# A change to a kernel

A Trainium2 kernel in Tile for eight cores. Each change is traced through the code before it is run; then its result is given, and at the end why.

## The inputs

From the reference program:

~~~python
kernel_name = 'mk_cond_seq_d2_seqx_r2_dd6e07'
~~~

The reference program's inputs, by name, type and shape, before any split over the cores:

~~~text
x: bfloat16 [8, 1024, 512]
cond_2048: bfloat16 [8, 1024]
mask_BxS_ff1: bfloat16 [8, 1024]
L0_cond_norm_w: bfloat16 [512]
L0_cond_norm_b: bfloat16 [512]
L0_cond_q_w: bfloat16 [512, 512]
L0_cond_q_b: bfloat16 [512]
L0_cond_k_w: bfloat16 [512, 512]
L0_cond_k_b: bfloat16 [512]
L0_cond_v_w: bfloat16 [512, 512]
L0_cond_v_b: bfloat16 [512]
L0_cond_emb_w: bfloat16 [1024, 1024]
L0_cond_emb_b: bfloat16 [1024]
L0_cond_sb_norm_w: bfloat16 [512]
L0_cond_sb_norm_b: bfloat16 [512]
L0_cond_out_w: bfloat16 [512, 512]
L0_cond_out_b: bfloat16 [512]
L1_cond_ln_g: bfloat16 [512]
L1_cond_ln_b: bfloat16 [512]
L1_cond_ada_w: bfloat16 [1536, 1024]
L1_cond_ada_b: bfloat16 [1536]
L1_cond_in_proj_w: bfloat16 [2048, 512]
L1_cond_conv_w: bfloat16 [1024, 4]
L1_cond_conv_b: bfloat16 [1024]
L1_cond_x_proj_w: bfloat16 [96, 1024]
L1_cond_dt_proj_w: bfloat16 [1024, 64]
L1_cond_dt_proj_b: bfloat16 [1024]
L1_cond_A_log: bfloat16 [1024, 16]
L1_cond_D_param: bfloat16 [1024]
L1_cond_out_proj_w: bfloat16 [512, 1024]
~~~

## The kernel

This version passes the check below.

~~~python
import concourse.bass as bass
import concourse.tile as tile
from concourse import mybir
BF = mybir.dt.bfloat16
F32 = mybir.dt.float32
I32 = mybir.dt.int32
ALU = mybir.AluOpType
ACTF = mybir.ActivationFunctionType
AX = mybir.AxisListType
T = 1024
D = 512
H = 16
DI = 1024
N = 16
BLOCKS = [256, 256, 256, 256]
OFFS = [sum(BLOCKS[:i]) for i in range(len(BLOCKS))]
NB = len(BLOCKS)
TBM = 256
SAFE = 3600.0
BIG = 1.0e36
DA_LEAD = 3
R0, R1, R2 = 0.6, 2.0, 1.1
CB = 5
EV = 2
def input_shard_spec():
    ax = ("core_a", "core_b", "hbm")
    return {
        "x": (ax, None, None),
        "cond_2048": (ax, None),
        "mask_BxS_ff1": (ax, None),
    }
def kernel(tc, ins, outs):
    nc = tc.nc
    out_d = outs[0]
    V, S, G, PE, SY = nc.vector, nc.scalar, nc.gpsimd, nc.tensor, nc.sync
    from contextlib import ExitStack
    with ExitStack() as es:
        cp = es.enter_context(tc.sbuf_pool(name="const", bufs=1))
        at = es.enter_context(tc.sbuf_pool(name="attn", bufs=2))
        pS = es.enter_context(tc.tile_pool(name="pS", bufs=2, space=bass.MemoryType.PSUM))
        pB = es.enter_context(tc.tile_pool(name="pB", bufs=2, space=bass.MemoryType.PSUM))
        pY = es.enter_context(tc.tile_pool(name="pY", bufs=1, space=bass.MemoryType.PSUM))
        pG = es.enter_context(tc.tile_pool(name="pG", bufs=2, space=bass.MemoryType.PSUM))
        dr = es.enter_context(tc.tile_pool(name="dram", bufs=2, space=bass.MemoryType.DRAM))
        def gen(shape, dt, name):
            return pG.tile(shape, dt, name=name, tag="gen")
        rot = [0]
        def gen0(shape, dt, name):
            pool, tag = ((pG, "gen"), (pS, "S"), (pB, "b"))[rot[0] % 3]
            rot[0] += 1
            return pool.tile(shape, dt, name=name, tag=tag)
        def gen1(shape, dt, name):
            pool, tag = ((pG, "gen"), (pB, "b"))[rot[0] % 2]
            rot[0] += 1
            return pool.tile(shape, dt, name=name, tag=tag)
        def run(g):
            for _ in g:
                pass
        su_cm = tc.sbuf_pool(name="start", bufs=2)
        su = su_cm.__enter__()
        wk = su
        xs = su.tile([128, 8, D], BF, name="xs", bufs=1)
        x_r = ins["x"].rearrange("b (s p) d -> (b p) s d", p=128)
        vrow = su.tile([128, 3, 128], BF, name="vrow", bufs=1)
        V.memset(vrow[:].rearrange("p a c -> p (a c)"), 0.0)
        rows = {}
        def ld_rows(grp, items, eng):
            r0 = 0
            for k, n in items:
                rows[k] = (grp, r0, n)
                if k in ("cond_2048", "mask_BxS_ff1"):
                    eng.dma_start(out=vrow[r0:r0 + n, grp, :], in_=ins[k].rearrange("b (r c) -> (b r) c", c=128))
                elif k in ("L0_cond_q_b", "L0_cond_k_b"):
                    eng.dma_start(out=vrow[r0:r0 + 5, grp, 0:96], in_=ins[k][0:480].rearrange("(r c) -> r c", c=96))
                    eng.dma_start(out=vrow[r0 + 5:r0 + 6, grp, 0:32], in_=ins[k][480:512].rearrange("(r c) -> r c", c=32))
                else:
                    eng.dma_start(out=vrow[r0:r0 + n, grp, :], in_=ins[k].rearrange("(r c) -> r c", c=128))
                r0 += n
            return r0
        NR = [ld_rows(0, [("L0_cond_norm_w", 4), ("L0_cond_norm_b", 4)], S)]
        for s in range(4):
            SY.dma_start(out=xs[:, 2 * s:2 * s + 2, :], in_=x_r[:, 2 * s:2 * s + 2, :])
        NR.append(ld_rows(1, [("L0_cond_k_b", 6), ("L0_cond_q_b", 6), ("mask_BxS_ff1", 8)], G))
        wk_ = su.tile([128, 4, D], BF, name="wk_", bufs=1)
        S.dma_start(out=wk_[:], in_=ins["L0_cond_k_w"].rearrange("(k p) e -> p k e", p=128))
        wq_ = su.tile([128, 4, D], BF, name="wq_", bufs=1)
        S.dma_start(out=wq_[:], in_=ins["L0_cond_q_w"].rearrange("(k p) e -> p k e", p=128))
        wv = su.tile([128, 4, D], BF, name="wv", bufs=1)
        SY.dma_start(out=wv[:], in_=ins["L0_cond_v_w"].rearrange("(k p) e -> p k e", p=128))
        mrow = su.tile([128, T], BF, name="mrow", bufs=1)
        SY.dma_start(out=mrow[:], in_=ins["mask_BxS_ff1"].rearrange("b t -> (b t)").partition_broadcast(128))
        ident = cp.tile([128, 128], BF, name="ident")
        V.memset(ident[:], 1.0)
        G.affine_select(out=ident[:], in_=ident[:], pattern=[[1, 128]], base=0, channel_multiplier=-1,
                        compare_op=ALU.is_equal, fill=0.0)
        sel = cp.tile([128, TBM], BF, name="sel")
        V.memset(sel[:], 0.0)
        V.memset(sel[0:1, :], 1.0)
        vbrow = su.tile([128, D], BF, name="vbrow", bufs=1)
        V.memset(vbrow[:], 0.0)
        SY.dma_start(out=vbrow[0:1, :], in_=ins["L0_cond_v_b"].rearrange("(o e) -> o e", o=1))
        NR.append(ld_rows(2, [("cond_2048", 8), ("L0_cond_sb_norm_w", 4), ("L0_cond_sb_norm_b", 4), ("L0_cond_emb_b", 8),
                          ("L1_cond_ln_g", 4), ("L1_cond_ln_b", 4), ("L1_cond_ada_b", 12), ("L1_cond_D_param", 8)], G))
        embw = su.tile([128, 8, DI], BF, name="embw", bufs=1)
        ew_r = ins["L0_cond_emb_w"].rearrange("(k p) e -> p k e", p=128)
        for c in range(2):
            SY.dma_start(out=embw[:, 4 * c:4 * c + 4, :], in_=ew_r[:, 4 * c:4 * c + 4, :])
        wo = cp.tile([128, 4, D], BF, name="wo")
        SY.dma_start(out=wo[:], in_=ins["L0_cond_out_w"].rearrange("(k p) e -> p k e", p=128))
        obrow = cp.tile([128, D], BF, name="obrow")
        V.memset(obrow[:], 0.0)
        SY.dma_start(out=obrow[0:1, :], in_=ins["L0_cond_out_b"].rearrange("(o e) -> o e", o=1))
        cbrow = cp.tile([128, DI], BF, name="cbrow")
        G.memset(cbrow[:], 0.0)
        SY.dma_start(out=cbrow[0:1, :], in_=ins["L1_cond_conv_b"].rearrange("(o e) -> o e", o=1))
        cw = cp.tile([128, 8, 4], BF, name="cw")
        SY.dma_start(out=cw[:], in_=ins["L1_cond_conv_w"].rearrange("(e p) k -> p e k", p=128))
        al = cp.tile([128, 8, N], BF, name="al")
        SY.dma_start(out=al[:], in_=ins["L1_cond_A_log"].rearrange("(e p) n -> p e n", p=128))
        cbc = su.tile([128, DI], BF, name="cbc", bufs=1)
        SY.dma_start(out=cbc[:], in_=ins["cond_2048"].rearrange("b t -> (b t)").partition_broadcast(128))
        kT = cp.tile([98, 6, T], BF, name="kT")
        qT = cp.tile([96, 6, T], BF, name="qT")
        qz = cp.tile([98, H, TBM], BF, name="qz")
        V.memset(kT[0:96, 5, :], 0.0)
        V.memset(qT[0:96, 5, :], 0.0)
        G.memset(kT[96:98, :, :].rearrange("p h t -> p (h t)"), 0.0)
        G.memset(kT[96:97, :, :].rearrange("p h t -> p (h t)"), 1.0)
        G.memset(qz[:].rearrange("p h t -> p (h t)"), 0.0)
        G.memset(qz[96:98, :, :].rearrange("p h t -> p (h t)"), 1.0)
        czs = su.tile([16, T], BF, name="czs", bufs=1)
        V.memset(czs[:], 0.0)
        cz = dr.tile([16, T], BF, name="cz", tag="cz", bufs=1)
        SY.dma_start(out=cz[:], in_=czs[:])
        blk3 = su.tile([96, 3], BF, name="blk3", bufs=1)
        V.memset(blk3[:], 0.0)
        for a in range(3):
            V.memset(blk3[32 * a:32 * a + 32, a:a + 1], 1.0)
        ipns = []
        for e in range(4):
            ipn = su.tile([128, 4, D], BF, name="ipn", tag="ipn", bufs=4)
            SY.dma_start(out=ipn[:], in_=ins["L1_cond_in_proj_w"][512 * e:512 * e + 512, :].rearrange(
                "(j p) d -> p j d", p=128))
            ipns.append(ipn)
        def rstd_of(var_ap, n, name):
            v = at.tile([128, 8], F32, name=name + "_v", tag="rs_v")
            y = at.tile([128, 8], F32, name=name + "_y", tag="rs_y", bufs=4)
            t = at.tile([128, 8], F32, name=name + "_t", tag="rs_t")
            V.tensor_scalar(v[:, :n], var_ap, 1e-5, None, ALU.add)
            V.tensor_scalar(y[:, :n].bitcast(I32), v[:, :n].bitcast(I32), 1, None, ALU.arith_shift_right)
            V.tensor_scalar(y[:, :n].bitcast(I32), y[:, :n].bitcast(I32), -1.0, float(0x5F3759DF), ALU.mult, ALU.add)
            for _ in range(2):
                V.tensor_tensor(t[:, :n], y[:, :n], y[:, :n], ALU.mult)
                V.scalar_tensor_tensor(t[:, :n], t[:, :n], -0.5, v[:, :n], ALU.mult, ALU.mult)
                V.scalar_tensor_tensor(y[:, :n], t[:, :n], 1.5, y[:, :n], ALU.add, ALU.mult)
            return y
        ET = mybir.EngineType
        man = tc.manual_schedule(engines={ET.PE, ET.Activation, ET.DVE})
        man.__enter__()
        st = su.tile([128, 8, 6], F32, name="st0", bufs=1)
        mv0 = su.tile([128, 8, 2], F32, name="mv0", bufs=1)
        xh = su.tile([128, 8, D], BF, name="xh", bufs=1)
        xT = su.tile([128, 4, T], BF, name="xT", bufs=1)
        for c in range(2):
            for s in range(4 * c, 4 * c + 4):
                V.bn_stats(st[:, s, :], xs[:, s, :])
            for s in range(4 * c, 4 * c + 4):
                V.bn_aggr(mv0[:, s, :], st[:, s, :])
            rs0 = rstd_of(mv0[:, 4 * c:4 * c + 4, 1], 4, "ln0")
            for s in range(4 * c, 4 * c + 4):
                V.tensor_scalar(xh[:, s, :], xs[:, s, :], mv0[:, s, 0:1], rs0[:, s - 4 * c:s - 4 * c + 1],
                                ALU.subtract, ALU.mult)
        vc = cp.tile([128, 3, 52], F32, name="vc")
        def vec_group(grp, eng):
            vps = gen0([128, 128], BF, "vps")
            PE.transpose(vps[:], vrow[:, grp, :], ident[:])
            (eng.copy if eng is S else eng.tensor_copy)(vc[:, grp, 0:NR[grp]], vps[:, 0:NR[grp]])
        def vec(k):
            g, a, n = rows[k]
            return vc[:, g, a:a + n]
        nw, nb = vec("L0_cond_norm_w"), vec("L0_cond_norm_b")
        def x_tr(c):
            for k in range(4):
                pt = gen0([128, 4, 128], BF, "xTp")
                for s in range(4):
                    PE.transpose(pt[:, s, :], xh[:, 4 * c + s, 128 * k:128 * k + 128], ident[:])
                dst = xT[:, k, 512 * c:512 * c + 512]
                src = pt[:].rearrange("p s t -> p (s t)")
                if c == 0 or k % 2 == 0:
                    S.activation(dst, src, ACTF.Identity, bias=nb[:, k:k + 1], scale=nw[:, k:k + 1])
                else:
                    V.tensor_scalar(dst, src, nw[:, k:k + 1], nb[:, k:k + 1], ALU.mult, ALU.add)
        kb, qb = vec("L0_cond_k_b"), vec("L0_cond_q_b")
        def qk_proj(t, half):
            m = 96 if t < 5 else 32
            for w, o, which in ((wk_, kT, 0), (wq_, qT, 1)):
                ps = gen0([96, 512], F32, "qkp")
                for k in range(4):
                    PE.matmul(ps[0:m, :], w[:, k, 96 * t:96 * t + m], xT[:, k, 512 * half:512 * half + 512],
                              start=(k == 0), stop=(k == 3))
                dst = o[0:m, t, 512 * half:512 * half + 512]
                if which == 0:
                    S.activation(dst, ps[0:m, :], ACTF.Identity, bias=kb[0:m, t:t + 1])
                else:
                    V.tensor_scalar(dst, ps[0:m, :], qb[0:m, t:t + 1], None, ALU.add)
        va = cp.tile([128, 8, H, 33], BF, name="va")
        def v_proj(s):
            ps = gen0([128, 512], F32, "vp")
            for k in range(4):
                PE.matmul(ps[:], xT[:, k, 128 * s:128 * s + 128], wv[:, k, :], start=(k == 0), stop=False)
            PE.matmul(ps[:], sel[:, 0:128], vbrow[:], start=False, stop=True)
            src = ps[:].rearrange("p (h c) -> p h c", c=32)
            if s % 2 == 0:
                V.tensor_scalar(va[:, s, :, 0:32], src, mv_[:, s:s + 1], None, ALU.mult)
            else:
                S.activation(va[:, s, :, 0:32], src, ACTF.Copy, scale=mv_[:, s:s + 1])
            G.tensor_copy(va[:, s, :, 32:33], mw[:, s:s + 1].unsqueeze(2).broadcast_to((128, H, 1)))
        sqp = pY.tile([128, 2, 6, 8, 3], F32, name="sqp", tag="yps")
        sqs = {}
        def squares(t):
            for w, o in ((0, qT), (1, kT)):
                sq = sqs[t, w] = su.tile([96, T], BF, name="sq", tag="sq", bufs=3)
                if w == 0:
                    V.tensor_tensor(sq[:], o[0:96, t, :], o[0:96, t, :], ALU.mult)
                else:
                    S.activation(sq[:], o[0:96, t, :], ACTF.Square)
        def norms(t):
            for w in range(2):
                for s in range(8):
                    PE.matmul(sqp[:, w, t, s, :], sqs[t, w][:, 128 * s:128 * s + 128], blk3[:],
                              start=(t == 0 and w == 0 and s == 0), stop=True, skip_group_check=True)
        vec_group(0, S)
        x_tr(0)
        vec_group(1, V)
        for t in range(6):
            if t == 3:
                x_tr(1)
            qk_proj(t, 0)
        for t in range(6):
            qk_proj(t, 1)
            squares(t)
            if t > 0:
                norms(t - 1)
        mmax = cp.tile([128, 1], F32, name="mmax")
        V.reduce_max(mmax[:], mrow[:], AX.X)
        mw = cp.tile([128, 8], F32, name="mw")
        V.tensor_scalar(mw[:], vec("mask_BxS_ff1"), mmax[:], 1.0e6, ALU.subtract, ALU.mult)
        S.activation(mw[:], mw[:], ACTF.Exp)
        mv_ = cp.tile([128, 8], F32, name="mv_")
        V.tensor_tensor(mv_[:], mw[:], vec("mask_BxS_ff1"), ALU.mult)
        v_proj(0)
        norms(5)
        v_proj(1)
        mx = su.tile([128, 2], BF, name="mx", bufs=1)
        mxf = su.tile([128, 2], F32, name="mxf", bufs=1)
        V.reduce_max(mxf[:], sqp[:].rearrange("p w t s j -> p w (t s j)"), AX.X)
        V.tensor_scalar(mx[:], mxf[:], 1.01, None, ALU.mult)
        mxp = gen0([1, 2, 128], BF, "mxp")
        for w in range(2):
            PE.transpose(mxp[:, w, :], mx[:, w:w + 1], ident[:])
        mxa = su.tile([1, 2], F32, name="mxa", bufs=1)
        V.reduce_max(mxa[:], mxp[:], AX.X)
        flag = su.tile([1, 1], F32, name="flag", bufs=1)
        V.tensor_tensor(flag[:], mxa[:, 0:1], mxa[:, 1:2], ALU.mult)
        flagi = su.tile([1, 1], I32, name="flagi", bufs=1)
        V.tensor_scalar(flag[:], flag[:], SAFE, None, ALU.is_le)
        V.tensor_scalar(flagi[:], flag[:], -1.0, 1.0, ALU.mult, ALU.add)
        for s in range(2, 8):
            v_proj(s)
        vec_group(2, V)
        cb_ = cp.tile([128, 8], BF, name="cb_")
        cth = cp.tile([128, 8], F32, name="cth")
        chalf = cp.tile([128, 8], F32, name="chalf")
        ev = cp.tile([128, 8], F32, name="ev")
        s0 = {}
        def affine(name, wv_, bv_, sc, sh, half):
            a = cp.tile([128, 4], F32, name=name + "a")
            b = cp.tile([128, 4], F32, name=name + "b")
            t1 = cp.tile([128, 4], F32, name=name + "t")
            V.tensor_scalar(t1[:], sc, 1.0, None, ALU.add)
            V.tensor_tensor(a[:], wv_, t1[:], ALU.mult)
            V.tensor_tensor(b[:], bv_, t1[:], ALU.mult)
            V.tensor_tensor(b[:], b[:], sh, ALU.add)
            if half:
                V.tensor_scalar(a[:], a[:], 0.5, None, ALU.mult)
                V.tensor_scalar(b[:], b[:], 0.5, None, ALU.mult)
            return a, b
        cwf = cp.tile([128, 8, 4], F32, name="cwf")
        V.tensor_scalar(cwf[:], cw[:], 0.5, None, ALU.mult)
        cdg = cp.tile([128, 8, 4, 128], BF, name="cdg")
        ddg = cp.tile([128, 8, 128], BF, name="ddg")
        dpar = vec("L1_cond_D_param")
        for e in range(8):
            for k in range(4):
                G.tensor_scalar(cdg[:, e, k, :], ident[:], cwf[:, e, k:k + 1], 1.0, ALU.mult, ALU.mult)
            G.tensor_scalar(ddg[:, e, :], ident[:], dpar[:, e:e + 1], 1.0, ALU.mult, ALU.mult)
        nA = cp.tile([128, 8, N], F32, name="nA")
        S.activation(nA[:], al[:], ACTF.Exp)
        V.tensor_scalar(nA[:], nA[:], -1.0, None, ALU.mult)
        hl = cp.tile([128, 8, N], F32, name="hl")
        halo = cp.tile([128, 8, 3], BF, name="halo")
        G.memset(halo[:], 0.0)
        ybuf = {}
        nt_of = (6, 5, 5)
        def fill_q(t0, tb):
            for a in range(3):
                V.tensor_copy(qz[32 * a:32 * a + 32, a:a + 3 * nt_of[a] - 2:3, 0:tb],
                              qT[32 * a:32 * a + 32, 0:nt_of[a], t0:t0 + tb])
            SY.dma_start(out=qz[96:97, :, 0:tb], in_=cz[:, t0:t0 + tb].rearrange("(o h) t -> o h t", o=1))
        HG = 7
        def attn_prep(i):
            ybuf[i] = at.tile([128, 2, D], BF, name=f"y{i}", tag="y", bufs=1)
            fill_q(OFFS[i], BLOCKS[i])
        cur = {}
        def attn_unit(i, h, mg):
            tb = BLOCKS[i]
            ns, gm = tb // 128, 512 // tb
            hh = h % HG
            nh = min(HG, H - (h - hh))
            pool, tag = (pB, "b") if i == 0 and mg % 2 == 1 else (pS, "S")
            sp = pool.tile([128, gm, tb], F32, name="sps", tag=tag)
            for g in range(gm):
                m = gm * mg + g
                PE.matmul(sp[:, g, :], kT[:, h // 3, 128 * m:128 * m + 128], qz[:, h, 0:tb], start=True, stop=True)
            yield
            pe = at.tile([128, gm, tb], BF, name="pexp", tag="pexp", bufs=5)
            S.activation(pe[:], sp[:], ACTF.Exp)
            yield
            yield
            if hh == 0 and mg == 0:
                cur["ps"] = pY.tile([128, ns, HG, 33], F32, name="yps", tag="yps")
            yp = cur["ps"]
            for g in range(gm):
                m = gm * mg + g
                for s in range(ns):
                    PE.matmul(yp[:, s, hh, :], pe[:, g, 128 * s:128 * s + 128], va[:, m, h, :],
                              start=(hh == 0 and m == 0 and s == 0), stop=(m == 7), skip_group_check=True)
            if hh == nh - 1 and mg == 8 // gm - 1:
                h0 = h - hh
                y = ybuf[i]
                rd = at.tile([128, ns, HG], F32, name="rden", tag="rden")
                V.reciprocal(rd[:, :, 0:nh], yp[:, :, 0:nh, 32])
                for s in range(ns):
                    V.tensor_tensor(y[:, s, 32 * h0:32 * (h0 + nh)].rearrange("p (h c) -> p h c", c=32),
                                    yp[:, s, 0:nh, 0:32], rd[:, s, 0:nh].unsqueeze(2).broadcast_to((128, nh, 32)),
                                    ALU.mult)
        def attn_list(i):
            return [(i, h, mg) for h in range(H) for mg in range(BLOCKS[i] // 64)]
        man.__exit__(None, None, None)
        fv = nc.values_load(flagi[0:1, 0:1], min_val=0, max_val=1)
        with tc.If(fv > 0):
            mb = su.tile([1, T], F32, name="mb", bufs=1)
            V.tensor_scalar(mb[:], mrow[0:1, :], mmax[0:1, :], 1.0e6, ALU.subtract, ALU.mult)
            mbb = su.tile([1, T], BF, name="mbb", bufs=1)
            V.tensor_copy(mbb[:], mb[:])
            for t in range(6):
                SY.dma_start(out=kT[97:98, t, :], in_=mbb[:])
            V.memset(mw[:], 1.0)
            V.tensor_copy(mv_[:], vec("mask_BxS_ff1"))
            for s in range(8):
                v_proj(s)
            cm = su.tile([128, 8, 16], F32, name="cm", bufs=1)
            for i in range(4):
                fill_q(i * TBM, TBM)
                for s in range(2):
                    for h in range(H):
                        m2 = su.tile([128, 2], F32, name="m2", tag="m2")
                        for half in range(2):
                            sp = gen([128, 512], F32, "smx")
                            PE.matmul(sp[:], qz[:, h, 128 * s:128 * s + 128], kT[:, h // 3, 512 * half:512 * half + 512],
                                      start=True, stop=True)
                            V.reduce_max(m2[:, half:half + 1], sp[:], AX.X)
                        V.tensor_tensor(cm[:, 2 * i + s, h:h + 1], m2[:, 0:1], m2[:, 1:2], ALU.max)
            cmb = su.tile([128, 8, 16], BF, name="cmb", bufs=1)
            V.tensor_scalar(cmb[:], cm[:], -1.0, None, ALU.mult)
            for s in range(8):
                ct = gen([16, 128], BF, "ctp")
                PE.transpose(ct[:], cmb[:, s, :], ident[:])
                V.tensor_copy(czs[:, 128 * s:128 * s + 128], ct[:])
            SY.dma_start(out=cz[:], in_=czs[:])
        wip = cp.tile([128, 4, 2 * DI], BF, name="wip")
        def p_wip(e):
            pt = gen([128, 4, 128], BF, "wtp")
            for k in range(4):
                PE.transpose(pt[:, k, :], ipns[e // 4][:, e % 4, 128 * k:128 * k + 128], ident[:])
            dst = wip[:, :, 128 * e:128 * e + 128]
            V.tensor_scalar(dst, pt[:], 1.0 if e < 8 else 0.5, None, ALU.mult)
        wxp = cp.tile([128, 8, 96], BF, name="wxp")
        wdt = cp.tile([128, 8, 128], BF, name="wdt")
        wop = cp.tile([128, 8, D], BF, name="wop")
        adv = cp.tile([128, 12], F32, name="adv")
        ctb = su.tile([128, DI], BF, name="ctb", bufs=1)
        def p_cond():
            V.tensor_scalar(chalf[:], vec("cond_2048"), 0.5, None, ALU.mult)
            S.activation(cth[:], chalf[:], ACTF.Tanh)
            V.scalar_tensor_tensor(cb_[:], cth[:], 1.0, chalf[:], ALU.add, ALU.mult)
            S.activation(ctb[:], cbc[:], ACTF.Tanh, scale=0.5)
            V.scalar_tensor_tensor(ctb[:], ctb[:], 1.0, cbc[:], ALU.add, ALU.mult)
        def p_emb():
            eps_ = gen([128, 8], F32, "embps")
            for e in range(8):
                for k in range(8):
                    PE.matmul(eps_[:, e:e + 1], embw[:, k, 128 * e:128 * e + 128], cb_[:, k:k + 1],
                              start=(k == 0), stop=(k == 7))
            V.tensor_tensor(ev[:], eps_[:], vec("L0_cond_emb_b"), ALU.add)
            s0["ab"] = affine("s0", vec("L0_cond_sb_norm_w"), vec("L0_cond_sb_norm_b"), ev[:, 0:4], ev[:, 4:8], True)
        aws = {}
        def p_ada_ld(c):
            aw = su.tile([128, 2, DI], BF, name="aw", tag="aw", bufs=2)
            SY.dma_start(out=aw[:], in_=ins["L1_cond_ada_w"][256 * c:256 * c + 256, :].rearrange("(j p) c -> p j c", p=128))
            aws[c] = aw
        def p_ada(c, j):
            if j == 0:
                p_ada_ld(c)
            junk = su.tile([128, DI], BF, name="junk", bufs=1, tag="junk")
            e = 2 * c + j
            V.scalar_tensor_tensor(junk[:], aws[c][:, j, :], 0.5, ctb[:], ALU.mult, ALU.mult, accum_out=adv[:, e:e + 1])
            if e == 11:
                V.tensor_tensor(adv[:], adv[:], vec("L1_cond_ada_b"), ALU.add)
                s0["ab1"] = affine("s1", vec("L1_cond_ln_g"), vec("L1_cond_ln_b"), adv[:, 4:8], adv[:, 0:4], False)
        def p_small():
            nt = su.tile([96, DI], BF, name="xpn", bufs=1)
            SY.dma_start(out=nt[:], in_=ins["L1_cond_x_proj_w"][:, :])
            pt = gen([128, 8, 96], BF, "wtp2")
            for e in range(8):
                PE.transpose(pt[:, e, :], nt[:, 128 * e:128 * e + 128], ident[0:96, 0:96])
            V.tensor_copy(wxp[:], pt[:])
            nt = su.tile([128, 8, 128], BF, name="dtn", bufs=1)
            G.memset(nt[:].rearrange("p e r -> p (e r)"), 0.0)
            SY.dma_start(out=nt[:, :, 0:64], in_=ins["L1_cond_dt_proj_w"].rearrange("(e p) r -> p e r", p=128))
            SY.dma_start(out=nt[:, :, 96:97], in_=ins["L1_cond_dt_proj_b"].rearrange("(e p o) -> p e o", p=128, o=1))
            pt = gen([128, 8, 128], BF, "wtp3")
            for e in range(8):
                PE.transpose(pt[:, e, :], nt[:, e, :], ident[:])
            V.tensor_copy(wdt[:], pt[:])
            V.tensor_scalar(cbrow[:], cbrow[:], 0.5, None, ALU.mult)
        def p_wop(j):
            opn = su.tile([128, DI], BF, name="opn", tag="opn")
            SY.dma_start(out=opn[:], in_=ins["L1_cond_out_proj_w"][128 * j:128 * j + 128, :])
            V.tensor_scalar(opn[:], opn[:], adv[:, 8 + j:9 + j], None, ALU.mult)
            pt = gen([128, 8, 128], BF, "wtp4")
            for e in range(8):
                PE.transpose(pt[:, e, :], opn[:, 128 * e:128 * e + 128], ident[:])
            V.tensor_copy(wop[:, :, 128 * j:128 * j + 128], pt[:])
        prep = [p_cond, p_emb]
        prep += [lambda c=c, j=j: p_ada(c, j) for c in range(6) for j in range(2)]
        prep += [lambda e=e: p_wip(e) for e in range(16)]
        prep += [p_small]
        prep += [lambda j=j: p_wop(j) for j in range(4)]
        def attn_run(i, rate):
            attn_prep(i)
            yield
            todo, live, acc = attn_list(i), [], 0.0
            while todo or live:
                for g in list(live):
                    try:
                        next(g)
                    except StopIteration:
                        live.remove(g)
                acc += rate() if callable(rate) else rate
                while todo and acc >= 1.0:
                    acc -= 1.0
                    g = attn_unit(*todo.pop(0))
                    next(g)
                    live.append(g)
                yield
        done = k = 0
        with tc.manual_schedule(engines={ET.PE, ET.Activation}):
            for _ in attn_run(0, 1):
                k += 1
                want = min(len(prep), len(prep) * k // (16 * BLOCKS[0] // 64))
                while done < want:
                    prep[done]()
                    done += 1
        while done < len(prep):
            prep[done]()
            done += 1
        s0a, s0b = s0["ab"]
        s1a, s1b = s0["ab1"]
        B = {}
        su_cm.__exit__(None, None, None)
        wk = es.enter_context(tc.sbuf_pool(name="late", bufs=2, reuse_waits="tile"))
        def layer_norm(src, ns, name):
            stt = wk.tile([128, 2, 6], F32, name="st", tag="st")
            mv = wk.tile([128, 2, 2], F32, name="mv", tag="mv")
            for s in range(ns):
                V.bn_stats(stt[:, s, :], src[:, s, :])
                V.bn_aggr(mv[:, s, :], stt[:, s, :])
            rs = rstd_of(mv[:, 0:ns, 1], ns, name)
            yn = wk.tile([128, 2, D], BF, name="yn", tag="yn", bufs=1)
            for s in range(ns):
                V.tensor_scalar(yn[:, s, :], src[:, s, :], mv[:, s, 0:1], rs[:, s:s + 1], ALU.subtract, ALU.mult)
            return yn
        def together(gens):
            live = list(gens)
            while live:
                for g in list(live):
                    try:
                        next(g)
                    except StopIteration:
                        live.remove(g)
                if live:
                    yield
        def staggered(gens, gap):
            todo, live, n = list(gens), [], 0
            while todo or live:
                for g in list(live):
                    try:
                        next(g)
                    except StopIteration:
                        live.remove(g)
                if todo and n % gap == 0:
                    g = todo.pop(0)
                    try:
                        next(g)
                        live.append(g)
                    except StopIteration:
                        pass
                n += 1
                if todo or live:
                    yield
        early = [True]
        def genf(shape, dt, name):
            return gen1(shape, dt, name) if early[0] else gen(shape, dt, name)
        def tr4(src, ns, k, name):
            pt = genf([128, ns, 128], BF, name)
            for s in range(ns):
                PE.transpose(pt[:, s, :], src[:, s, 128 * k:128 * k + 128], ident[:])
            return pt[:].rearrange("p s t -> p (s t)")
        later = []
        cload, live_c = [], [0]
        def load_c():
            while cload and live_c[0] < CB:
                i, g, cd = cload.pop(0)
                tb = BLOCKS[i]
                ng = 1024 // tb
                Cb = wk.tile([128, ng, tb], BF, name="Cb", tag="Cb", bufs=CB)
                SY.dma_start(out=Cb[:].rearrange("p n t -> p (n t)"),
                             in_=cd[ng * g:ng * g + ng, :].rearrange("n t -> (n t)").partition_broadcast(128))
                B[i]["C"].append(Cb)
                live_c[0] += 1
        def front(i):
            tb = BLOCKS[i]
            ns, gp, ng = tb // 128, 512 // tb, 1024 // tb
            b = B[i] = dict(u={}, z={})
            x1 = b["x1"] = wk.tile([128, 2, D], BF, name="x1", tag="x1", bufs=3)
            SY.dma_start(out=x1[:, 0:ns, :], in_=x_r[:, OFFS[i] // 128:OFFS[i] // 128 + ns, :])
            yn = layer_norm(ybuf[i], ns, "lnb")
            hT = wk.tile([128, 4, tb], BF, name="hT", tag="hT")
            yield
            def l0t(k):
                ptf = tr4(yn, ns, k, "ynp")
                yield
                xh_ = wk.tile([128, tb], BF, name="xh_", tag="xh_")
                th = wk.tile([128, tb], BF, name="th", tag="th")
                S.activation(th[:], ptf, ACTF.Tanh, bias=s0b[:, k:k + 1], scale=s0a[:, k:k + 1])
                V.tensor_scalar(xh_[:], ptf, s0a[:, k:k + 1], s0b[:, k:k + 1], ALU.mult, ALU.add)
                yield
                V.scalar_tensor_tensor(hT[:, k, :], th[:], 1.0, xh_[:], ALU.add, ALU.mult)
            yield from staggered([l0t(k) for k in range(4)], 1)
            yield
            def l0b(s):
                ps = genf([128, D], F32, "ops")
                for k in range(4):
                    PE.matmul(ps[:], hT[:, k, 128 * s:128 * s + 128], wo[:, k, :], start=(k == 0), stop=False)
                PE.matmul(ps[:], sel[:, 0:128], obrow[:], start=False, stop=True)
                yield
                V.tensor_tensor(x1[:, s, :], ps[:], x1[:, s, :], ALU.add)
            yield from staggered([l0b(s) for s in range(ns)], 1)
            xn = layer_norm(x1, ns, "lnc")
            xnT = wk.tile([128, 4, tb], BF, name="xnT", tag="hT")
            yield
            def l1t(k):
                ptf = tr4(xn, ns, k, "xnp")
                yield
                if early[0]:
                    V.tensor_scalar(xnT[:, k, :], ptf, s1a[:, k:k + 1], s1b[:, k:k + 1], ALU.mult, ALU.add)
                else:
                    S.activation(xnT[:, k, :], ptf, ACTF.Identity, bias=s1b[:, k:k + 1], scale=s1a[:, k:k + 1])
            yield from staggered([l1t(k) for k in range(4)], 1)
            yield
            def inproj(ps, e0):
                for g in range(gp):
                    e = e0 + g
                    for k in range(4):
                        PE.matmul(ps[:, g, :], wip[:, k, 128 * e:128 * e + 128], xnT[:, k, :],
                                  start=(k == 0), stop=(k == 3))
            def inx(e0):
                xin = wk.tile([128, gp, tb + 3], BF, name="xin", tag="xin")
                ps = genf([128, gp, tb], F32, "ips")
                inproj(ps, e0)
                G.tensor_copy(xin[:, :, 0:3], halo[:, e0:e0 + gp, :])
                yield
                (V.tensor_copy if early[0] else S.copy)(xin[:, :, 3:tb + 3], ps[:])
                yield
                if i + 1 < NB:
                    G.tensor_copy(halo[:, e0:e0 + gp, :], xin[:, :, tb:tb + 3])
                pc = genf([128, gp, tb], F32, "cps")
                for g in range(gp):
                    e = e0 + g
                    for k in range(4):
                        PE.matmul(pc[:, g, :], cdg[:, e, k, :], xin[:, g, k:k + tb], start=(k == 0), stop=False)
                    PE.matmul(pc[:, g, :], cbrow[:, 128 * e:128 * e + 128], sel[:, 0:tb], start=False, stop=True)
                yield
                th = wk.tile([128, gp, tb], BF, name="thu", tag="thu")
                S.activation(th[:], pc[:], ACTF.Tanh)
                yield
                ut = wk.tile([128, gp, tb], BF, name="u", tag="u", bufs=6)
                V.scalar_tensor_tensor(ut[:], th[:], 1.0, pc[:], ALU.add, ALU.mult)
                for g in range(gp):
                    b["u"][e0 + g] = ut[:, g, :]
            yield from staggered([inx(e) for e in range(0, 8, gp)], 3 if i else 2)
            yield
            ps = genf([96, tb], F32, "xdp")
            for e in range(8):
                PE.matmul(ps[:], wxp[:, e, :], b["u"][e], start=(e == 0), stop=(e == 7))
            xd = wk.tile([128, tb], BF, name="xd", tag="xd")
            G.memset(xd[96:128, :], 1.0)
            yield
            V.tensor_copy(xd[0:96, :], ps[:])
            cd = dr.tile([16, tb], BF, name="cd", tag="cd", bufs=4)
            SY.dma_start(out=cd[:], in_=xd[80:96, :])
            yield
            b["C"] = []
            cload.extend((i, g, cd) for g in range(N // ng))
            def bdiag():
                bp = genf([128, ns, 128], BF, "btp")
                for s in range(ns):
                    PE.transpose(bp[:, s, :], xd[:, 128 * s:128 * s + 128], ident[:])
                yield
                Bt = wk.tile([128, ns, 16], BF, name="Bt", tag="Bt")
                V.tensor_copy(Bt[:], bp[:, :, 64:80])
                yield
                b["dB"] = {}
                for g in range(4):
                    for s in range(ns):
                        dB = wk.tile([128, 4, 128], BF, name="dB", tag="dB", bufs=16)
                        G.affine_select(out=dB[:], in_=Bt[:, s, 4 * g:4 * g + 4].unsqueeze(2).broadcast_to((128, 4, 128)),
                                        pattern=[[0, 4], [1, 128]], base=0, channel_multiplier=-1,
                                        compare_op=ALU.is_equal, fill=0.0)
                        b["dB"][g, s] = dB
                        yield
            def dtchain():
                zr = wk.tile([128, 8, tb], BF, name="zr", tag="zr", bufs=1)
                def dtp(e0):
                    ps = genf([128, gp, tb], F32, "dtp")
                    for g in range(gp):
                        PE.matmul(ps[:, g, :], wdt[:, e0 + g, :], xd[:], start=True, stop=True)
                    yield
                    (V.tensor_copy if early[0] else S.copy)(zr[:, e0:e0 + gp, :], ps[:])
                yield from staggered([dtp(e) for e in range(0, 8, gp)], 1)
                yield
                dt_ = b["dt"] = wk.tile([128, 8, tb], BF, name="dt_", tag="dt_")
                zf = zr[:].rearrange("p e t -> p (e t)")
                df = dt_[:].rearrange("p e t -> p (e t)")
                V.tensor_scalar(df, zf, 40.0, None, ALU.min)
                yield
                S.activation(df, df, ACTF.Exp)
                yield
                S.activation(df, df, ACTF.Ln, bias=1.0)
                yield
                yield
                V.tensor_tensor(df, df, zf, ALU.max)
                yield
                du = wk.tile([128, 8, tb], BF, name="du", tag="zr", bufs=1)
                if i > 0:
                    a0 = b["a0"] = wk.tile([128, 8, N], F32, name="a0", tag="a0")
                    G.tensor_tensor(a0[:], nA[:], dt_[:, :, 0:1].broadcast_to((128, 8, N)), ALU.mult)
                for e in range(8):
                    (G if i > 0 else V).tensor_tensor(du[:, e, :], dt_[:, e, :], b["u"][e], ALU.mult)
                    if e % 2 == 1 and i:
                        yield
                    if e == 1 and i > 0:
                        S.activation(a0[:], a0[:], ACTF.Exp)
                G.memset(dt_[:, :, 0:1], BIG)
                yield
                b["dT"] = wk.tile([128, ns, DI], BF, name="dT", tag="dT")
                def dtt(s):
                    pt = genf([128, 8, 128], BF, "dup")
                    for e in range(8):
                        PE.transpose(pt[:, e, :], du[:, e, 128 * s:128 * s + 128], ident[:])
                    yield
                    V.tensor_copy(b["dT"][:, s, :], pt[:].rearrange("p e t -> p (e t)"))
                yield from staggered([dtt(s) for s in range(ns)], 1)
            def inz(e0):
                ps = genf([128, gp, tb], F32, "zps")
                inproj(ps, 8 + e0)
                yield
                th = wk.tile([128, gp, tb], BF, name="thz", tag="thu")
                S.activation(th[:], ps[:], ACTF.Tanh)
                yield
                zt = wk.tile([128, gp, tb], BF, name="z", tag="z", bufs=6)
                V.scalar_tensor_tensor(zt[:], th[:], 1.0, ps[:], ALU.add, ALU.mult)
                for g in range(gp):
                    b["z"][e0 + g] = zt[:, g, :]
            def zchain():
                for _ in range(4):
                    yield
                yield from staggered([inz(e) for e in range(0, 8, gp)], 3)
            if i > 1:
                yield from together([dtchain(), bdiag(), zchain()])
            else:
                later.append(staggered([inz(e) for e in range(0, 8, gp)], 3))
                yield from together([dtchain(), bdiag()])
        STEPS = [(i, j, n0) for i in range(NB) for j in range(8) for n0 in range(0, N, 512 // BLOCKS[i])]
        st_ = {}
        def geo(i):
            return BLOCKS[i] // 128, 512 // BLOCKS[i], BLOCKS[i]
        def sc_c(i, j):
            if i > 0:
                c = st_["c", i, j] = wk.tile([128, N], BF, name="c", tag="c", bufs=3)
                G.tensor_tensor(c[:], B[i]["a0"][:, j, :], hl[:, j, :], ALU.mult)
        def sc_dA(p):
            i, j, n0 = STEPS[p]
            ns, w, tb = geo(i)
            dA = st_["dA", p] = wk.tile([128, w, tb], F32, name="dA", tag="dA", bufs=DA_LEAD + 1)
            for n in range(w):
                S.activation(dA[:, n, :], B[i]["dt"][:, j, :], ACTF.Exp, scale=nA[:, j, n0 + n:n0 + n + 1])
        def sc_b(p):
            i, j, n0 = STEPS[p]
            ns, w, tb = geo(i)
            bp = st_["b", p] = pB.tile([128, w, tb], F32, name="bps", tag="b")
            for s in range(ns):
                PE.matmul(bp[:, :, 128 * s:128 * s + 128], B[i]["dT"][:, s, 128 * j:128 * j + 128],
                          B[i]["dB"][n0 // 4, s][:, n0 % 4:n0 % 4 + w, :], start=(s == 0), stop=(i == 0),
                          skip_group_check=True)
            if i > 0:
                PE.matmul(bp[:, :, 0], ident[:], st_["c", i, j][:, n0:n0 + w], start=False, stop=True,
                          skip_group_check=True)
        def sc_scan(p):
            i, j, n0 = STEPS[p]
            ns, w, tb = geo(i)
            ng = 2 * w
            lo, r = n0 - n0 % ng, n0 % ng
            if r == 0:
                st_["h", i, j, lo] = wk.tile([128, ng, tb], BF, name="h", tag="h", bufs=5)
            h = st_["h", i, j, lo]
            V.tensor_tensor_scan(h[:, r:r + w, :].rearrange("p n t -> p (n t)"),
                                 st_.pop(("dA", p))[:].rearrange("p n t -> p (n t)"),
                                 st_.pop(("b", p))[:].rearrange("p n t -> p (n t)"), 0.0, ALU.mult, ALU.add)
            if r:
                if i + 1 < NB:
                    G.tensor_copy(hl[:, j, lo:lo + ng].unsqueeze(2), h[:, :, tb - 1:tb])
                G.tensor_tensor(h[:], h[:], B[i]["C"][lo // ng][:], ALU.mult)
                if j == 7:
                    live_c[0] -= 1
        def sc_y(p):
            i, j, n0 = STEPS[p]
            ns, w, tb = geo(i)
            ng = 2 * w
            lo, r = n0 - n0 % ng, n0 % ng
            if not r:
                return
            if lo == 0:
                st_["y"] = pY.tile([128, tb], F32, name="ysum", tag="ysum")
                PE.matmul(st_["y"][:], ddg[:, j, :], B[i]["u"][j], start=True, stop=False)
            h = st_.pop(("h", i, j, lo))
            for n in range(ng):
                PE.matmul(st_["y"][:], ident[:], h[:, n, :], start=False, stop=(lo + n == N - 1))
        def sc_yz(p):
            i, j, n0 = STEPS[p]
            ns, w, tb = geo(i)
            if n0 + w < N:
                return
            if j == 0:
                B[i]["yz"] = wk.tile([128, 8, tb], BF, name="yz", tag="yz", bufs=1)
            V.tensor_tensor(B[i]["yz"][:, j, :], st_["y"][:], B[i]["z"][j], ALU.mult)
            if i == NB - 1:
                for s in range(ns):
                    if j == 0:
                        st_["fps", s] = gen([128, D], F32, "fps")
                    PE.matmul(st_["fps", s][:], B[i]["yz"][:, j, 128 * s:128 * s + 128], wop[:, j, :],
                              start=(j == 0), stop=(j == 7))
        def outp(i):
            b = B[i]
            ns = BLOCKS[i] // 128
            mines = []
            for s in range(ns):
                mine = wk.tile([128, D], BF, name="mine", tag="mine")
                if i == NB - 1:
                    ps = st_["fps", s]
                else:
                    ps = gen([128, D], F32, "fps")
                    for e in range(8):
                        PE.matmul(ps[:], b["yz"][:, e, 128 * s:128 * s + 128], wop[:, e, :], start=(e == 0), stop=(e == 7))
                yield
                V.tensor_tensor(mine[:], ps[:], b["x1"][:, s, :], ALU.add)
                mines.append(mine)
            yield
            for s in range(ns):
                for c in range(2):
                    every = wk.tile([128, 8, 256], BF, name="every", tag="every", bufs=EV)
                    mc = mines[s][:, 256 * c:256 * c + 256]
                    with tc.collective(replica_groups=[list(range(8))], shared_outs=[every[:]], sems=1) as cc:
                        (recv,) = cc.sems
                        cc.remote_dma_broadcast_einops(every[:], mc, remote_sem=recv, repeat="R p f -> S p R f")
                        cc.wait_inc(recv, 16, acquire=[every[:]])
                    t0 = OFFS[i] + 128 * s
                    o = out_d[:, t0:t0 + 128, 256 * c:256 * c + 256].rearrange("r p d -> p r d")
                    SY.dma_start(out=o, in_=every[:])
                    for _ in range(8 if i + 1 < NB else 0):
                        yield
        def chain(*gens):
            for g in gens:
                yield from g
                yield
        def idle(n):
            for _ in range(n):
                yield
        rate_now = [R0]
        def attn_all():
            for i in range(1, NB):
                yield from attn_run(i, lambda: rate_now[0])
                ready.append(i)
                rate_now[0] = R2
        ready, okay = [], set()
        with tc.manual_schedule(engines={ET.PE, ET.Activation, ET.DVE, ET.Pool, ET.SP}):
            bgs = [attn_all()]
            def whole(i):
                yield from front(i)
                okay.add(i)
                bgs.extend(later)
                later.clear()
            def advance():
                for g in list(bgs):
                    try:
                        next(g)
                    except StopIteration:
                        bgs.remove(g)
                while ready:
                    bgs.insert(0, whole(ready.pop(0)))
                load_c()
            for _ in whole(0):
                advance()
            early[0] = False
            rate_now[0] = R1
            total = len(STEPS)
            first = {(i, j): p for p, (i, j, n0) in reversed(list(enumerate(STEPS)))}
            cj = sorted(first, key=first.get)
            pa = pb = pn = pc = tick = 0
            due = []
            while pn < total or due or bgs:
                if pn < total and STEPS[pn][1:] == (0, 0) and STEPS[pn][0] > 0 and STEPS[pn][0] - 1 not in st_:
                    st_[STEPS[pn][0] - 1] = True
                    bgs.append(chain(idle(4), outp(STEPS[pn][0] - 1)))
                while pc < len(cj) and first[cj[pc]] <= pn + 4 and cj[pc][0] in okay:
                    sc_c(*cj[pc])
                    pc += 1
                while pa < total and pa <= pn + DA_LEAD and STEPS[pa][0] in okay:
                    sc_dA(pa)
                    pa += 1
                while pb < min(total, pn + 2) and STEPS[pb][0] in okay:
                    sc_b(pb)
                    pb += 1
                if pn < min(pa, pb):
                    sc_scan(pn)
                    due += [(tick + 3, sc_y, pn), (tick + 4, sc_yz, pn)]
                    pn += 1
                for d in [d for d in due if d[0] <= tick]:
                    d[1](d[2])
                    due.remove(d)
                advance()
                tick += 1
            run(outp(NB - 1))
~~~

## The check

Each version is built for the chip and then run in the instruction-level simulator with its race detector on. The run must end, and the outputs must be finite and agree with the reference within bounds. A version can fail by a data race, a semaphore race, a deadlock, NaN or inf, wrong values, a read of memory that it has not written, or a refusal by the build. The simulator fills memory that was never written with NaN and refuses most reads of bytes that still belong to an earlier tile. Tile gives a tile its slot at its first write; tiles of one tag take their slots in the order in which the code first writes them, while other ready work may be reordered; a deadlock over slots is found when the kernel is built.

## Change 1, to the kernel above

~~~diff
--- before.py
+++ after.py
@@ -12,7 +12,7 @@
 H = 16
 DI = 1024
 N = 16
-BLOCKS = [256, 256, 256, 256]
+BLOCKS = [256, 256, 256, 128, 128]
 OFFS = [sum(BLOCKS[:i]) for i in range(len(BLOCKS))]
 NB = len(BLOCKS)
 TBM = 256
~~~

### Trace

1. The diff has one hunk. `BLOCKS` becomes 256, 256, 256, 128, 128, so `OFFS` is 0, 256, 512, 768, 896 and `NB` is 5. Every shape made from `tb`, `ns`, `gm`, `gp`, `ng` and `w` is touched, with `STEPS`, the `i + 1 < NB` tests, and the pacing of attention, `front` and scans over rotating tags (`y`, `x1`, `dt_`, `dT`, `a0`, `u`, `dB`, `dA`).

2. Attention shapes at tb=128: gm = 4, and `BLOCKS[i] // 64` = 2 equals `8 // gm` = 2. `sps` is 4×128 fp32 = 2048 B, one bank. `yps` is 1×7×33×4 = 924 B, below the 1848 B of ns=2. The closing test `mg == 8 // gm - 1` is met at mg=1. Consistent.

3. Front shapes: ns=1, gp=4, ng=8. `xin` is 4×131×2 = 1048 B against 1036 B. The conv reads columns k..k+127 of 131, all written. `Cb` is [128,8,128], two per block, matching `h` with ng = 2·w = 8. `dB` uses n0//4 = 0..3 with n0%4 = 0 and w=4. These indices close.

4. Carries: block 3 copies `halo` and `hl` because 3+1<5. Block 4 reads them, and `st_["fps", s]` is used for block 4, s=0 only. `outp(3)` takes the generic branch. The fallback still uses `range(4)` with TBM. No uncovered read.

5. Does pacing still free slots in time? The last block has `manual_schedule` over PE, Activation, DVE, Pool and SP, so those queues keep written order. A write that needs a release from readers written later can close a cycle. Ticks must be counted.

6. `front(0)` yields 1+5+1+2+1+4+1+10+1+1+1+13 = 41 times. At R0=0.6 about 24 of 64 units of attention 1 are started. At R1=2.0 the other 40 take about 20 ticks, so attention 1 ends near tick 23. `front(1)` takes 48 ticks and ends near 72. Scan block 0 is finished by then, so scan 1 runs about 72 to 136.

7. Attention 2 at R2=1.1 takes 58 ticks plus pipeline and ends near 87. `front(2)` runs 87 to 135. Scan 2 has 8×8 = 64 steps at one per tick, about 137 to 201.

8. Attention 3 has only 32 units: about 33 ticks, ending near 121. `front(3)` starts there, while `front(2)` is active. Attention 4 ends near 155, and `front(4)` starts. Nothing in `attn_all` or `whole` waits for a scan.

9. Tag `dt_` has the pool default of 2 buffers. `front(3)` has 1+5+1+1+1+4+1+7+1+1+1 = 24 yields before its chain and 3 more to `V.tensor_scalar(df, zf, 40.0, None, ALU.min)`, so it writes near 148, after the readers of block 1 (done near 136). That one closes. The same write of `front(4)` falls near 155+27 = 182 and needs the slot of block 2.

10. Who still reads block 2's `dt_`? `sc_dA` does, `S.activation(dA[:, n, :], B[i]["dt"][:, j, :], ...)`, three steps ahead of the scan, up to about tick 198. At 182 roughly 16 steps of it are not yet written. The DVE write therefore waits for Activation reads placed later.

11. Can Activation reach them alone? `dA` has `bufs=DA_LEAD + 1` = 4, and each slot is freed by `V.tensor_tensor_scan`, which stands behind the blocked write on DVE. Activation stops after at most a few steps, DVE stops at the `min`, and the cycle closes. The former schedule had attention 3 at 64 units, a `dt_` write near 186, and only block 1's slot (free near 136) to wait for, with no fifth front.

12. Other tags: `u` (6 buffers) takes block 4's second tile near 175, against release of block 2's second near 172, which is tight. `zr` (1 buffer) is rewritten near 146, after `du` of block 2 is read near 135. `dB` indices 28..31 need only block 1. `a0` and `dT` have two buffers and face the same shortage after `dt_`.

13. Forecast: shapes and values agree, but the short attention lets `front(4)` overtake scan 2. The two-buffer `dt_` tag then forms a DVE/Activation cycle over slots, found when the kernel is built. The tick count has an error of a few ticks against a margin of about 16.

Verdict before the run: it deadlocks (chance of passing: 12 in 100).

### Result

The version deadlocked.

~~~text
concourse.bass_interp.DeadlockException: Deadlock detected!
Tile Cb_8680 (needed by I-8681, InstDMACopy from kernel.py::538) is waiting for a slot of tag 'Cb' (without tag= or offset=, a tile's tag is its name) of pool 'late' (bufs=5); all of that tag's slots are held by Cb_6630, Cb_7051, Cb_7121, Cb_7197, Cb_7616.
Tile dt__8460 (needed by I-8461, InstTensorScalarPtr from kernel.py::656) is waiting for a slot of tag 'dt_' (without tag= or offset=, a tile's tag is its name) of pool 'late' (bufs=2); all of that tag's slots are held by dt__6774, dt__7686.
Tile bps_8500 (needed by I-8501, InstMatmult from kernel.py::724) is waiting for a slot of tag 'b' of pool 'pB' (bufs=2); all of that tag's slots are held by bps_8453, bps_8467.
If the tiles on a line above must be live at the same time, raise bufs= for their tag or give some of them another tag.
Core 0, ins I-8472, InstTensorScalarPtr from kernel.py::738 deadlocked waiting for instruction I-8461, InstTensorScalarPtr from kernel.py::656 to start in instruction I-8472
Core 0, ins I-8477, InstActivation from kernel.py::658 deadlocked waiting for instruction I-8461, InstTensorScalarPtr from kernel.py::656 to complete in instruction I-8477
Core 0, ins I-8498, InstActivation from kernel.py::718 deadlocked waiting for instruction I-8477, InstActivation from kernel.py::658 to start in instruction I-8498
Core 0, ins I-8499, InstActivation from kernel.py::718 deadlocked waiting for instruction I-8498, InstActivation from kernel.py::718 to start in instruction I-8499
Core 0, ins I-8502, InstMatmult from kernel.py::724 deadlocked waiting for instruction I-8501, InstMatmult from kernel.py::724 to start in instruction I-8502
Core 0, ins I-8503, InstMatmult from kernel.py::728 deadlocked waiting for instruction I-8502, InstMatmult from kernel.py::724 to start in instruction I-8503
[cut]
~~~

## Trying a fix

Steps 9 to 11 found this fault: `dt__8460`, needed by I-8461, is block 4's `dt_`; `dt__6774` and `dt__7686` fill its two slots. `front(4)` must wait for scan 2, and attention must pause too, since `y` has `bufs=1`; a gate before `ready.append(i)` supplies both.

~~~diff
--- before.py
+++ after.py
@@ -812,4 +812,6 @@
             for i in range(1, NB):
                 yield from attn_run(i, lambda: rate_now[0])
+                while i > 1 and STEPS[pn][0] < i - 1:
+                    yield
                 ready.append(i)
                 rate_now[0] = R2
~~~

Every `sc_dA` of block i-2 is written before `front(i)` starts, so `dt_`, `dT` and `a0` have a free slot. `front(3)` starts near tick 136 and `front(4)` near 201. The new risk is `outp` sharing tag `gen` with a front: at most two such tiles overlap. `yz` of block 3 is written near T+7, one tick after `outp(2)` writes its last matmuls, which is tight but in order. Chance of passing: 87 in 100.

The patched version passed the check.

The run bears out the gate for the check; it was not run on a chip. The patch cures the fault but orders more than needed: `front(3)`, which already closed in step 9, moves from near 121 to near 136, and attention 4 starts later. "`front(4)` must wait for scan 2" is too strict as well: only its part from the `dt_` write on, 27 ticks after its start, must follow the last `sc_dA` of block 2. "attention must pause too" is false for `front(4)`, since no attention 5 exists; the pause protects `y` only for the held `front(3)`. A larger `bufs` for `dt_`, `dT` and `a0`, untested, is another place.

## Why change 1 failed

On manually scheduled queues the written order stands, so a write that needs a slot must not precede, on its own queue or through others, the last reads that free that slot. The rule comes from the message and the code's `manual_schedule`. With four blocks of 256 the last `dt_` write, near tick 186, is block 3's and needs block 1's slot, last read near 133.

On a chip. The build stops while the instructions are being ordered, so no program exists and nothing reaches a chip.

The trace in hindsight. Steps 8 to 11 decided it. The recount keeps 41 and 48 yields, 24 yields before the chain, and writes near 148 and 182. The message prints a shorter edge than the one through the four `dA` slots of step 11: Exp I-8477 of the new front stands ahead of I-8498 on Activation.

Step 12 is false in "release of block 2's second near 172". That `u` tile is last read by the `ddg` matmul of j=3, at scan step 25 plus 3 ticks, near 165. The write near 175 thus has about ten ticks, and the message lists no `u` wait. The result settles the margin doubt in step 13.

To carry over. When a change alters block sizes or pacing in a kernel with manually ordered queues, recount where each later front first writes a rotating tag against the last written reader of the tile whose slot it needs; for the two-buffer `dt_` that tile is the one of the block two before. Include instructions of the new front that stand ahead of those readers on their queue.
